# A change to a kernel

A Trainium2 kernel in Tile. Each change is traced through the code before it is run; then its result is given, and at the end why.

## The inputs

From the reference program:

~~~python
kernel_name = 'mk_decoder_preln_d1_seqx_r8_2b5367'
~~~

The reference program's inputs, by name, type and shape:

~~~text
x: float32 [16, 64, 512]
ctx_4096: float32 [16, 64, 512]
mask_1x1xSxS2_ff0: float32 [1, 1, 64, 64]
L0_xattn_Wq: float32 [4096, 512]
L0_xattn_Wk: float32 [1024, 512]
L0_xattn_Wv: float32 [1024, 512]
L0_xattn_Wo: float32 [512, 4096]
L0_xattn_q_norm_w: float32 [128]
L0_xattn_k_norm_w: float32 [128]
L0_ffn_gate_w: float32 [16, 512]
L0_ffn_bias: float32 [16]
L0_ffn_Wg: float32 [16, 256, 512]
L0_ffn_Wu: float32 [16, 256, 512]
L0_ffn_Wd: float32 [16, 512, 256]
L0_ffn_Sg: float32 [256, 512]
L0_ffn_Su: float32 [256, 512]
L0_ffn_Sd: float32 [512, 256]
~~~

## The kernel

This version passes the check below.

~~~python
from contextlib import ExitStack
import concourse.bass as bass
import concourse.tile as tile
from concourse import mybir
from concourse._compat import with_exitstack
from concourse.masks import make_identity, make_upper_triangular
F32 = mybir.dt.float32
I32 = mybir.dt.int32
AF = mybir.ActivationFunctionType
ALU = mybir.AluOpType
AX = mybir.AxisListType
P = 128
N, C, L = 16, 64, 512
NT = N * C // P
DC = L // P
KVH, GRP, HD = 8, 4, 128
E, FI = 16, 256
TOPK = 4
LH = L // 2
LE = 8
GE = 4
EPS = 1e-5
RB = NT
NB = 47
SURE = 32
WB = 4
ROUND = float(3 << 22)
@with_exitstack
def decoder_layer(
    ctx: ExitStack,
    tc: tile.TileContext,
    x: bass.AP,
    ctxt: bass.AP,
    mask: bass.AP,
    wq: bass.AP,
    wk: bass.AP,
    wv: bass.AP,
    wo: bass.AP,
    qw: bass.AP,
    kw: bass.AP,
    gate: bass.AP,
    bias: bass.AP,
    wg: bass.AP,
    wu: bass.AP,
    wd: bass.AP,
    sg: bass.AP,
    su: bass.AP,
    sd: bass.AP,
    halves: bass.AP,
    blocks: bass.AP,
    before: bass.AP,
    out: bass.AP,
):
    nc = tc.nc
    V, S, T, G = nc.vector, nc.scalar, nc.tensor, nc.gpsimd
    const = ctx.enter_context(tc.tile_pool(name="const", bufs=1))
    keep = ctx.enter_context(tc.tile_pool(name="keep", bufs=1))
    small = ctx.enter_context(tc.tile_pool(name="small", bufs=4))
    heads = ExitStack()
    kvp = heads.enter_context(tc.tile_pool(name="kvp", bufs=1))
    wqp = heads.enter_context(tc.tile_pool(name="wqp", bufs=2))
    psum = ctx.enter_context(tc.tile_pool(name="psum", bufs=3, space=bass.MemoryType.PSUM))
    def bank(tag, bufs):
        return psum.tile([P, 512], F32, tag=tag, name=tag, bufs=bufs)
    def mm_bank():
        return bank("mm", 3)
    def tr_bank():
        return bank("tr", 2)
    def sc_bank():
        return bank("sc", 3)
    xnT = keep.tile([P, DC, NT * P], F32, tag="xnT", name="xnT")
    acc = keep.tile([P, NT, L], F32, tag="acc", name="acc")
    kT = kvp.tile([P, KVH, NT * P], F32, tag="kT", name="kT")
    v = kvp.tile([P, NT, KVH * HD], F32, tag="v", name="v")
    dram = ctx.enter_context(tc.tile_pool(name="dram", bufs=1, space=bass.MemoryType.DRAM))
    rows_d = dram.tile([NT * P + P, L], F32, tag="rows", name="rows_d")
    sums_d = dram.tile([NT * P + P, L], F32, tag="sums", name="sums_d")
    p1 = ExitStack()
    one = p1.enter_context(tc.tile_pool(name="one", bufs=1))
    two = p1.enter_context(tc.tile_pool(name="two", bufs=2))
    xs = one.tile([P, N, LH], F32, tag="xs", name="xs")
    xf = one.tile([P, N * LH], F32, tag="xn", name="xf")
    xn = xf.rearrange("p (n l) -> p n l", n=N)
    xg = xf.rearrange("p (g n e) -> p g n e", n=N, e=LE)
    wk_sb = one.tile([P, DC, KVH * HD], F32, tag="wk", name="wk_sb")
    wv_sb = one.tile([P, DC, KVH * HD], F32, tag="wv", name="wv_sb")
    ctx_tiles = {}
    def load_ctx(i):
        ct = two.tile([P, DC, P], F32, tag="ctx", name="ct")
        nc.sync.dma_start(ct, ctxt[i])
        ctx_tiles[i] = ct
    load_ctx(0)
    for h in range(2):
        cols = slice(h * 512, (h + 1) * 512)
        nc.sync.dma_start(wk_sb[:, :, cols], wk[:, :, cols])
    for q in range(4):
        for h in range(2):
            S.dma_start(
                xs[h * C : (h + 1) * C, 4 * q : 4 * q + 4, :],
                x[4 * q : 4 * q + 4, :, h * LH : (h + 1) * LH].rearrange("n c l -> c n l"),
            )
    load_ctx(1)
    for h in range(2):
        cols = slice(h * 512, (h + 1) * 512)
        nc.sync.dma_start(wv_sb[:, :, cols], wv[:, :, cols])
    ident = const.tile([P, P], F32, tag="ident", name="ident")
    make_identity(nc, ident)
    halves_sb = const.tile([P, P], F32, tag="halves", name="halves_sb")
    G.dma_start(halves_sb, halves)
    blocks_sb = const.tile([P, P], F32, tag="blocks", name="blocks_sb")
    G.dma_start(blocks_sb, blocks)
    before_sb = const.tile([P, E, E], F32, tag="before", name="before_sb")
    G.dma_start(before_sb, before.partition_broadcast(P))
    mask_sb = const.tile([P, C], F32, tag="mask", name="mask_sb")
    for h in range(2):
        G.dma_start(mask_sb[h * C : (h + 1) * C, :], mask)
    qw_sb = const.tile([P, 1], F32, tag="qw", name="qw_sb")
    G.dma_start(qw_sb, qw)
    kw_sb = const.tile([P, 1], F32, tag="kw", name="kw_sb")
    G.dma_start(kw_sb, kw)
    gate_sb = const.tile([P, DC, E], F32, tag="gate", name="gate_sb")
    G.dma_start(gate_sb, gate)
    bias_sb = const.tile([P, E], F32, tag="bias", name="bias_sb")
    G.dma_start(bias_sb, bias.partition_broadcast(P))
    eps_sb = const.tile([P, 1], F32, tag="eps", name="eps_sb")
    V.memset(eps_sb, EPS)
    wq_tiles = {}
    def load_wq(g):
        w = wqp.tile([P, DC, GRP * HD], F32, tag="wq", name="wq_sb")
        nc.sync.dma_start(w, wq[g])
        wq_tiles[g] = w
    def split_norm(dst_of, src):
        st = small.tile([P, N, 6], F32, tag="st", name="st", bufs=1)
        mv = small.tile([P, N, 2], F32, tag="mv", name="mv", bufs=1)
        for n in range(N):
            V.bn_stats(st[:, n, :], src[:, n, :])
            V.bn_aggr(mv[:, n, :], st[:, n, :])
        mh = small.tile([P, N], F32, tag="mh", name="mh", bufs=1)
        V.tensor_copy(mh, mv[:, :, 0])
        pm = tr_bank()
        T.matmul(pm[:, :N], halves_sb, mh, start=True, stop=True)
        mean = small.tile([P, N], F32, tag="mean", name="mean", bufs=1)
        V.tensor_copy(mean, pm[:, :N])
        dev = small.tile([P, N], F32, tag="dev", name="dev", bufs=1)
        V.tensor_sub(dev, mh, mean)
        V.tensor_mul(dev, dev, dev)
        V.tensor_add(dev, dev, mv[:, :, 1])
        pv = tr_bank()
        T.matmul(pv[:, :N], halves_sb, dev, start=True, stop=True)
        std = small.tile([P, N], F32, tag="std", name="std", bufs=1)
        S.activation(std, pv[:, :N], AF.Sqrt, bias=eps_sb)
        rstd = small.tile([P, N], F32, tag="rstd", name="rstd", bufs=1)
        V.reciprocal(rstd, std)
        for n in range(N):
            dst = dst_of(n)
            row = src[:, n, :]
            if len(dst.shape) == 3:
                row = row.rearrange("p (g e) -> p g e", e=LE)
            V.tensor_scalar(
                dst, row, mean[:, n : n + 1], rstd[:, n : n + 1], ALU.subtract, ALU.mult
            )
    def keys_values(i):
        ct = ctx_tiles.pop(i)
        if i + 2 < NT:
            load_ctx(i + 2)
        kraw = two.tile([P, KVH, HD], F32, tag="kraw", name="kraw")
        ss = small.tile([P, KVH], F32, tag="ss", name="ss")
        for h in range(2):
            kp = mm_bank()
            for d in range(DC):
                T.matmul(
                    kp, ct[:, d, :], wk_sb[:, d, h * 512 : (h + 1) * 512],
                    start=(d == 0), stop=(d == DC - 1),
                )
            kh = kraw[:, 4 * h : 4 * h + 4, :]
            S.activation(kh.rearrange("p h d -> p (h d)"), kp, AF.Square)
            V.tensor_reduce(ss[:, 4 * h : 4 * h + 4], kh, AX.X, ALU.add)
            V.tensor_copy(kh.rearrange("p h d -> p (h d)"), kp)
        for h in range(2):
            vp = mm_bank()
            for d in range(DC):
                T.matmul(
                    vp, ct[:, d, :], wv_sb[:, d, h * 512 : (h + 1) * 512],
                    start=(d == 0), stop=(d == DC - 1),
                )
            S.copy(v[:, i, h * 512 : (h + 1) * 512], vp)
        rk = small.tile([P, KVH], F32, tag="rk", name="rk")
        S.activation(rk, ss, AF.Sqrt, bias=eps_sb, scale=1.0 / HD)
        V.reciprocal(rk, rk)
        V.tensor_mul(kraw, kraw, rk.unsqueeze(2).to_broadcast([P, KVH, HD]))
        for h in range(2):
            tp = tr_bank()
            for j in range(4):
                T.transpose(tp[:, j * P : (j + 1) * P], kraw[:, 4 * h + j, :], ident)
            S.activation(
                kT[:, 4 * h : 4 * h + 4, i * P : (i + 1) * P],
                tp.rearrange("p (j t) -> p j t", j=4), AF.Copy, scale=kw_sb,
            )
    def batch_attention(q):
        g0 = q * GE * LE
        def group(g, rows=slice(0, P)):
            return xf[rows, (q * GE + g) * P : (q * GE + g + 1) * P]
        qp = tr_bank()
        for g in range(GE):
            T.transpose(qp[:, g * P : (g + 1) * P], group(g), ident)
        qt = two.tile([P, GE, P], F32, tag="qt1", name="qt1")
        S.copy(qt.rearrange("p g c -> p (g c)"), qp)
        probs = []
        for h in range(2):
            hs = slice(h * C, (h + 1) * C)
            sp = sc_bank()
            for g in range(GE):
                T.matmul(
                    sp[:, g * P : (g + 1) * P], group(g, hs), group(g, hs),
                    start=True, stop=True,
                )
            pr = two.tile([P, GE, P], F32, tag="pr", name="pr", bufs=3)
            V.scalar_tensor_tensor(
                pr, sp.rearrange("p (g m) -> p g m", g=GE), C**-0.5,
                blocks_sb.unsqueeze(1).to_broadcast([P, GE, P]), ALU.mult, ALU.add,
            )
            nm = small.tile([P, GE], F32, tag="nm", name="nm")
            V.tensor_reduce(nm, pr, AX.X, ALU.max, negate=True)
            rs = small.tile([P, GE], F32, tag="rs", name="rs")
            for g in range(GE):
                S.activation(
                    pr[:, g, :], pr[:, g, :], AF.Exp, bias=nm[:, g : g + 1],
                    accum_out=rs[:, g : g + 1],
                )
            V.reciprocal(rs, rs)
            V.tensor_mul(pr, pr, rs.unsqueeze(2).to_broadcast([P, GE, P]))
            probs.append(pr)
        mp = sc_bank()
        for h in range(2):
            tp = tr_bank()
            for g in range(GE):
                T.transpose(tp[:, g * P : (g + 1) * P], probs[h][:, g, :], ident)
            pt = two.tile([P, GE, P], F32, tag="pt1", name="pt1")
            S.copy(pt.rearrange("p g n -> p (g n)"), tp)
            for g in range(GE):
                T.matmul(
                    mp[h * C : (h + 1) * C, g * P : (g + 1) * P],
                    qt[:, g, h * C : (h + 1) * C], pt[:, g, :], start=True, stop=True,
                )
        xv = xs[:, :, g0 : g0 + GE * LE].rearrange("p n (g e) -> p g n e", e=LE)
        V.tensor_add(xv, mp.rearrange("p (g n e) -> p g n e", g=GE, e=LE), xv)
    keys_values(0)
    split_norm(lambda n: xg[:, :, n, :], xs)
    for n in range(N):
        xv = xs[:, n, :].rearrange("p (g e) -> p g e", e=LE)
        G.tensor_add(xv, xv, xg[:, :, n, :])
    keys_values(1)
    for i in range(4):
        batch_attention(2 * i)
        keys_values(i + 2)
        batch_attention(2 * i + 1)
    for h2 in range(2):
        for h in range(2):
            G.dma_start(
                acc[h2 * C : (h2 + 1) * C, :, h * LH : (h + 1) * LH],
                xs[h * C : (h + 1) * C, :, :].rearrange("c (i b) l -> c i b l", b=2)[:, :, h2, :],
            )
    split_norm(lambda n: xn[:, n, :], xs)
    load_wq(0)
    load_wq(1)
    keys_values(6)
    keys_values(7)
    for n0 in range(0, N, 4):
        for k in range(2):
            tp = tr_bank()
            for j in range(4):
                T.transpose(tp[:, j * P : (j + 1) * P], xn[:, n0 + j, k * P : (k + 1) * P], ident)
            for h in range(2):
                src = tp.rearrange("p (j h c) -> p j h c", j=4, h=2)[:, :, h, :]
                dst = xnT[:, 2 * h + k, n0 * C : (n0 + 4) * C].rearrange("p (j c) -> p j c", j=4)
                if h == 0:
                    V.tensor_copy(dst, src)
                else:
                    S.copy(dst, src)
    p1.close()
    work = heads.enter_context(tc.tile_pool(name="work", bufs=2))
    shared = ctx.enter_context(tc.tile_pool(name="shared", bufs=1, side="right"))
    route = ctx.enter_context(tc.tile_pool(name="route", bufs=1, side="right"))
    wo_tiles = {}
    def load_wo(g):
        w = work.tile([P, GRP, L], F32, tag="wo", name="wo_sb")
        nc.sync.dma_start(w, wo[g])
        wo_tiles[g] = w
    q_raw, q_ss, q_rs = {}, {}, {}
    def queries(g, u):
        if u == 0:
            q_ss[g] = small.tile([P, NT, GRP], F32, tag="qss", name="qss", bufs=2)
        w = wq_tiles[g]
        for i in (2 * u, 2 * u + 1):
            qp = mm_bank()
            for d in range(DC):
                T.matmul(
                    qp, xnT[:, d, i * P : (i + 1) * P], w[:, d, :],
                    start=(d == 0), stop=(d == DC - 1),
                )
            raw = work.tile([P, GRP, HD], F32, tag="qraw", name="qraw", bufs=10)
            S.activation(raw.rearrange("p h d -> p (h d)"), qp, AF.Square)
            V.tensor_reduce(q_ss[g][:, i, :], raw, AX.X, ALU.add)
            V.tensor_copy(raw.rearrange("p h d -> p (h d)"), qp)
            q_raw[g, i] = raw
        if u == NT // 2 - 1:
            rs = small.tile([P, NT, GRP], F32, tag="qrs", name="qrs", bufs=2)
            S.activation(rs, q_ss.pop(g), AF.Sqrt, bias=eps_sb, scale=1.0 / HD)
            V.reciprocal(rs, rs)
            q_rs[g] = rs
    def normed_queries(g, i):
        raw = q_raw.pop((g, i))
        V.tensor_mul(raw, raw, q_rs[g][:, i, :].unsqueeze(2).to_broadcast([P, GRP, HD]))
        tp = tr_bank()
        for j in range(GRP):
            T.transpose(tp[:, j * P : (j + 1) * P], raw[:, j, :], ident)
        qt = work.tile([P, 2, GRP, C], F32, tag="qt", name="qt", bufs=3)
        S.activation(
            qt.rearrange("p b h q -> p h b q"),
            tp.rearrange("p (h b q) -> p h b q", h=GRP, b=2), AF.Copy, scale=qw_sb,
        )
        return qt
    def softmaxed(g, u):
        sp = sc_bank()
        for j in range(2):
            i = 2 * u + j
            qt = normed_queries(g, i)
            for hp in range(2):
                for b in range(2):
                    k0 = i * P + b * C
                    at = ((j * 2 + hp) * 2 + b) * C
                    T.matmul(
                        sp[:, at : at + C], qt[:, b, 2 * hp : 2 * hp + 2, :],
                        kT[:, g, k0 : k0 + C], start=True, stop=True,
                    )
        pr = work.tile([P, 8, C], F32, tag="prob", name="prob")
        V.scalar_tensor_tensor(
            pr, sp.rearrange("p (a k) -> p a k", a=8), HD**-0.5,
            mask_sb.unsqueeze(1).to_broadcast([P, 8, C]), ALU.mult, ALU.add,
        )
        mx = small.tile([P, 8], F32, tag="mx", name="mx")
        V.tensor_reduce(mx, pr, AX.X, ALU.max)
        V.tensor_sub(pr, pr, mx.unsqueeze(2).to_broadcast([P, 8, C]))
        S.activation(pr, pr, AF.Exp)
        sm = small.tile([P, 8], F32, tag="sm", name="sm")
        V.tensor_reduce(sm, pr, AX.X, ALU.add)
        V.reciprocal(sm, sm)
        V.tensor_mul(pr, pr, sm.unsqueeze(2).to_broadcast([P, 8, C]))
        return pr
    def attended(g, u, pr):
        tp = tr_bank()
        for a in range(4):
            T.transpose(
                tp[:, a * P : (a + 1) * P], pr[:, 2 * a : 2 * a + 2, :], ident
            )
        pt = work.tile([P, 2, 2 * P], F32, tag="pt", name="pt")
        S.copy(pt.rearrange("p j t -> p (j t)"), tp)
        at = work.tile([P, 2 * GRP, P], F32, tag="at", name="at")
        pv = [sc_bank() for _ in range(2)]
        for j in range(2):
            for b in range(2):
                rows = slice(b * C, (b + 1) * C)
                T.matmul(
                    pv[b][:, j * 256 : (j + 1) * 256],
                    v[rows, 2 * u + j, g * HD : (g + 1) * HD], pt[rows, j, :],
                    start=True, stop=True,
                )
        V.tensor_copy(at[:, :, :C], pv[0].rearrange("p (a q) -> p a q", a=2 * GRP))
        S.copy(at[:, :, C:], pv[1].rearrange("p (a q) -> p a q", a=2 * GRP))
        return at
    def projected(g, u, at):
        w = wo_tiles[g]
        for j in range(2):
            i = 2 * u + j
            op = mm_bank()
            for h in range(GRP):
                T.matmul(
                    op, at[:, j * GRP + h, :], w[:, h, :], start=(h == 0), stop=(h == GRP - 1)
                )
            V.tensor_add(acc[:, i, :], op, acc[:, i, :])
    def normed_tile(i):
        st = small.tile([P, 6], F32, tag="st3", name="st3")
        mv = small.tile([P, 2], F32, tag="mv3", name="mv3")
        V.bn_stats(st, acc[:, i, :])
        V.bn_aggr(mv, st)
        rs = small.tile([P, 1], F32, tag="rs3", name="rs3")
        S.activation(rs, mv[:, 1:2], AF.Sqrt, bias=eps_sb)
        V.reciprocal(rs, rs)
        xm = route.tile([P, L], F32, tag="xm", name="xm", bufs=2)
        V.tensor_scalar(xm, acc[:, i, :], mv[:, 0:1], rs, ALU.subtract, ALU.mult)
        tp = tr_bank()
        for d in range(DC):
            T.transpose(tp[:, d * P : (d + 1) * P], xm[:, d * P : (d + 1) * P], ident)
        S.copy(xnT[:, :, i * P : (i + 1) * P], tp.rearrange("p (d t) -> p d t", d=DC))
        nc.sync.dma_start(rows_d[i * P : (i + 1) * P, :], xm)
    zero_sb = route.tile([P, L], F32, tag="xm", name="zero_sb", bufs=2)
    G.memset(zero_sb, 0.0)
    G.dma_start(sums_d[NT * P :, :], zero_sb)
    G.dma_start(rows_d[NT * P :, :], zero_sb)
    ones_sb = route.tile([P, P], F32, tag="ones", name="ones_sb")
    G.memset(ones_sb, 1.0)
    tri_sb = route.tile([P, P], F32, tag="tri", name="tri_sb")
    make_upper_triangular(nc, tri_sb, diag=False)
    iota_sb = route.tile([P, P], F32, tag="iota", name="iota_sb")
    G.iota(iota_sb, [[1, P]], channel_multiplier=0, allow_small_or_imprecise_dtypes=True)
    region_sb = route.tile([P, E], F32, tag="region", name="region_sb")
    G.iota(region_sb, [[NT * P, E]], channel_multiplier=0, allow_small_or_imprecise_dtypes=True)
    choice_sb = route.tile([P, TOPK, E], F32, tag="choice", name="choice_sb")
    G.iota(choice_sb, [[1, TOPK], [0, E]], channel_multiplier=0, allow_small_or_imprecise_dtypes=True)
    token_sb = route.tile([P, NT], F32, tag="token", name="token_sb")
    G.iota(token_sb, [[P, NT]], base=-NT * P, channel_multiplier=1, allow_small_or_imprecise_dtypes=True)
    part_i = route.tile([P, 1], I32, tag="parti", name="part_i")
    G.iota(part_i, [[0, 1]], channel_multiplier=1)
    owner_i = route.tile([P, 1], I32, tag="owneri", name="owner_i")
    V.tensor_single_scalar(owner_i, part_i, 3, ALU.logical_shift_right)
    first_i = route.tile([P, 1], I32, tag="firsti", name="first_i")
    V.tensor_single_scalar(first_i, part_i, RB - 1, ALU.bitwise_and)
    owner_sb = route.tile([P, 1], F32, tag="owner", name="owner_sb")
    V.tensor_copy(owner_sb, owner_i)
    first_sb = route.tile([P, 1], F32, tag="first", name="first_sb")
    V.tensor_copy(first_sb, first_i)
    V.tensor_scalar_mul(first_sb, first_sb, float(P))
    pad_sb = route.tile([P, 1], F32, tag="pad", name="pad_sb")
    V.tensor_copy(pad_sb, part_i)
    V.tensor_scalar_add(pad_sb, pad_sb, float(NT * P))
    taken = route.tile([P, NT + 1, E], F32, tag="taken", name="taken")
    V.memset(taken[:, 0, :], 0.0)
    def routed(i):
        lp = tr_bank()
        for d in range(DC):
            T.matmul(
                lp[:, :E], xnT[:, d, i * P : (i + 1) * P], gate_sb[:, d, :],
                start=(d == 0), stop=(d == DC - 1),
            )
        sc = route.tile([P, E], F32, tag="rsc", name="rsc", bufs=2)
        S.activation(sc, lp[:, :E], AF.Sigmoid)
        V.tensor_add(sc, sc, bias_sb)
        other = sc.unsqueeze(1).to_broadcast([P, E, E])
        own = sc.unsqueeze(2).to_broadcast([P, E, E])
        gt = route.tile([P, E, E], F32, tag="gt", name="gt", bufs=1)
        eq = route.tile([P, E, E], F32, tag="eq", name="eq", bufs=1)
        rank = route.tile([P, E], F32, tag="rank", name="rank", bufs=2)
        V.tensor_tensor(gt, other, own, ALU.is_gt)
        V.tensor_tensor(eq, other, own, ALU.is_equal)
        V.tensor_mul(eq, eq, before_sb)
        V.tensor_add(gt, gt, eq)
        V.tensor_reduce(rank, gt, AX.X, ALU.add)
        sel = route.tile([P, E], F32, tag="sel", name="sel", bufs=2)
        V.tensor_single_scalar(sel, rank, TOPK - 0.5, ALU.is_lt)
        cw = route.tile([P, E], F32, tag="cw", name="cw", bufs=2)
        den = route.tile([P, 1], F32, tag="den", name="den", bufs=2)
        V.tensor_mul(cw, sel, sc)
        V.tensor_reduce(den, cw, AX.X, ALU.add)
        V.tensor_scalar_add(den, den, 1e-20)
        V.reciprocal(den, den)
        V.tensor_scalar_mul(cw, cw, den)
        V.tensor_add(taken[:, i + 1, :], taken[:, i, :], sel)
        pp = tr_bank()
        T.matmul(pp[:, :E], ones_sb, taken[:, i, :], start=True, stop=False)
        T.matmul(pp[:, :E], tri_sb, sel, start=False, stop=True)
        slot = route.tile([P, E], F32, tag="slot", name="slot", bufs=2)
        V.tensor_add(slot, pp[:, :E], region_sb)
        oh = route.tile([P, TOPK, E], F32, tag="oh", name="oh", bufs=2)
        V.tensor_tensor(oh, rank.unsqueeze(1).to_broadcast([P, TOPK, E]), choice_sb, ALU.is_equal)
        pick = route.tile([P, 2, TOPK, E], F32, tag="pick", name="pick", bufs=2)
        V.tensor_mul(pick[:, 0], oh, slot.unsqueeze(1).to_broadcast([P, TOPK, E]))
        V.tensor_mul(pick[:, 1], oh, cw.unsqueeze(1).to_broadcast([P, TOPK, E]))
        got = route.tile([P, 2, TOPK], F32, tag="got", name="got", bufs=2)
        V.tensor_reduce(got, pick, AX.X, ALU.add)
        col = route.tile([P, TOPK], F32, tag="col", name="col", bufs=2)
        V.tensor_scalar(col, got[:, 0], 1.0 / P, (P - 1) / (2.0 * P), ALU.mult, ALU.subtract)
        V.tensor_scalar(col, col, ROUND, ROUND, ALU.add, ALU.subtract)
        row = route.tile([P, TOPK], F32, tag="row", name="row", bufs=2)
        V.scalar_tensor_tensor(row, col, -float(P), got[:, 0], ALU.mult, ALU.add)
        val = route.tile([P, TOPK], F32, tag="val", name="val", bufs=2)
        V.tensor_scalar(val, row, -1.0, token_sb[:, i : i + 1], ALU.mult, ALU.add)
        for k in range(TOPK):
            at_col = route.tile([P, P], F32, tag="atcol", name="at_col", bufs=4)
            V.tensor_scalar(at_col, iota_sb, col[:, k : k + 1], None, ALU.is_equal)
            at_row = route.tile([P, 2, P], F32, tag="atrow", name="at_row", bufs=4)
            V.tensor_scalar(
                at_row[:, 0], iota_sb, row[:, k : k + 1], val[:, k : k + 1], ALU.is_equal, ALU.mult
            )
            V.tensor_scalar(
                at_row[:, 1], iota_sb, row[:, k : k + 1], got[:, 1, k : k + 1], ALU.is_equal, ALU.mult
            )
            first, last = i == 0 and k == 0, i == NT - 1 and k == TOPK - 1
            T.matmul(
                table[:, : 2 * P], at_col, at_row.rearrange("p s t -> p (s t)"), start=first, stop=last
            )
    shared_w = {}
    def load_shared():
        sw1 = wqp.tile([P, 2, DC, FI], F32, tag="wq", name="sw1")
        sw2 = wqp.tile([P, FI // P, L], F32, tag="wq", name="sw2")
        nc.sync.dma_start(sw1[:, 0], sg)
        nc.sync.dma_start(sw1[:, 1], su)
        nc.sync.dma_start(sw2, sd)
        shared_w[1], shared_w[2] = sw1, sw2
    def shared_hidden(th):
        z = shared.tile([P, FI // P, 512], F32, tag="sz", name="sz", bufs=2)
        sw1 = shared_w[1]
        for ic in range(FI // P):
            ps = [sc_bank() for _ in range(2)]
            for s in range(2):
                for d in range(DC):
                    T.matmul(
                        ps[s], sw1[:, s, d, ic * P : (ic + 1) * P],
                        xnT[:, d, th * 512 : (th + 1) * 512],
                        start=(d == 0), stop=(d == DC - 1),
                    )
            si = shared.tile([P, 512], F32, tag="ssi", name="ssi", bufs=2)
            S.activation(si, ps[0], AF.Silu)
            V.tensor_mul(z[:, ic, :], ps[1], si)
        return z
    def shared_out(th, z, j):
        sw2 = shared_w[2]
        op = mm_bank()
        for ic in range(FI // P):
            T.matmul(
                op, z[:, ic, j * P : (j + 1) * P], sw2[:, ic, :],
                start=(ic == 0), stop=(ic == FI // P - 1),
            )
        i = th * 4 + j
        V.tensor_add(acc[:, i, :], op, acc[:, i, :])
        nc.sync.dma_start(sums_d[i * P : (i + 1) * P, :], acc[:, i, :])
    load_wo(0)
    for u in range(NT // 2):
        queries(0, u)
    late = None
    for g in range(KVH):
        if g + 2 < KVH:
            load_wq(g + 2)
        if g + 1 < KVH:
            load_wo(g + 1)
        else:
            load_shared()
            table = mm_bank()
        for u in range(NT // 2):
            pr = softmaxed(g, u)
            if late is not None:
                projected(*late)
                if late[0] == KVH - 1:
                    for i in (2 * late[1], 2 * late[1] + 1):
                        normed_tile(i)
                        routed(i)
            if g + 1 < KVH:
                queries(g + 1, u)
            late = (g, u, attended(g, u, pr))
    projected(*late)
    for i in (NT - 2, NT - 1):
        normed_tile(i)
    for i in (NT - 2, NT - 1):
        routed(i)
    totals = route.tile([P, E, RB], F32, tag="totals", name="totals")
    V.tensor_copy(totals, taken[:, NT, :].unsqueeze(2).to_broadcast([P, E, RB]))
    np_ = tr_bank()
    T.matmul(np_[:, 0:1], totals.rearrange("p e r -> p (e r)"), ones_sb[:, 0:1], start=True, stop=True)
    used = route.tile([P, 1], F32, tag="used", name="used")
    V.tensor_tensor(used, np_[:, 0:1], first_sb, ALU.is_gt)
    jp = tr_bank()
    T.matmul(jp[:, 0:1], tri_sb, used, start=True, stop=True)
    place = route.tile([P, 1], F32, tag="place", name="place")
    V.tensor_copy(place, jp[:, 0:1])
    chosen = route.tile([P, NB + 1], F32, tag="chosen", name="chosen")
    V.tensor_scalar(chosen, iota_sb[:, : NB + 1], place, used, ALU.is_equal, ALU.mult)
    table_sb = route.tile([P, 2 * P], F32, tag="table", name="table_sb")
    V.tensor_copy(table_sb, table[:, : 2 * P])
    bp = tr_bank()
    T.matmul(bp[:1, 128 : 128 + NB + 1], owner_sb, chosen, start=True, stop=True)
    T.matmul(bp[:1, 192 : 192 + NB + 1], ones_sb[:, 0:1], chosen, start=True, stop=True)
    T.matmul(bp[:, : NB + 1], table_sb[:, :P], chosen, start=True, stop=True)
    T.matmul(bp[:, 64 : 64 + NB + 1], table_sb[:, P:], chosen, start=True, stop=True)
    expert = route.tile([1, NB + 1], F32, tag="expert", name="expert")
    V.tensor_copy(expert, bp[:1, 128 : 128 + NB + 1])
    fresh = route.tile([1, NB + 1], F32, tag="fresh", name="fresh")
    V.memset(fresh, 1.0)
    runs, turns = (t[:, :SURE].rearrange("o (w r) -> o w r", w=WB) for t in (expert, fresh))
    V.tensor_tensor(turns[:, :, 1:], runs[:, :, 1:], runs[:, :, : SURE // WB - 1], ALU.not_equal)
    V.tensor_tensor(
        fresh[:, SURE + WB :], expert[:, SURE + WB :], expert[:, SURE : NB + 1 - WB], ALU.not_equal
    )
    V.tensor_mul(fresh, fresh, bp[:1, 192 : 192 + NB + 1])
    in_use = route.tile([1, 1], F32, tag="inuse", name="in_use")
    V.tensor_reduce(in_use, bp[:1, 192 : 192 + NB + 1], AX.X, ALU.add)
    steer = route.tile([1, 2, NB + 1], I32, tag="steer", name="steer")
    count = route.tile([1, 1], I32, tag="count", name="count")
    V.tensor_copy(count, in_use)
    V.tensor_copy(steer[:, 0, :], expert)
    V.tensor_copy(steer[:, 1, :], fresh)
    idx = route.tile([P, NB + 1], I32, tag="idx", name="idx")
    V.tensor_scalar_add(idx, bp[:, : NB + 1], pad_sb)
    weight = route.tile([P, NB + 1], F32, tag="weight", name="weight")
    V.tensor_copy(weight, bp[:, 64 : 64 + NB + 1])
    for th in range(2):
        z = shared_hidden(th)
        for j in range(4):
            shared_out(th, z, j)
    heads.close()
    moe = ctx.enter_context(tc.tile_pool(name="moe", bufs=2))
    w1_tiles = [moe.tile([P, 2, DC, FI], F32, tag=f"w1{b}", name="w1", bufs=1) for b in range(WB)]
    w2_tiles = [moe.tile([P, FI // P, L], F32, tag=f"w2{b}", name="w2", bufs=1) for b in range(WB)]
    def block(j):
        return SURE // WB * (j % WB) + j // WB if j < SURE else j
    def load_expert(j):
        b = block(j)
        e = nc.sync.value_load(steer[0:1, 0, b : b + 1], min_val=0, max_val=E - 1)
        new = nc.sync.value_load(steer[0:1, 1, b : b + 1], min_val=0, max_val=1)
        for dst, src in (
            (w1_tiles[j % WB][:, 0], wg), (w1_tiles[j % WB][:, 1], wu), (w2_tiles[j % WB], wd),
        ):
            nc.sync.dma_start(
                dst, src[bass.ds(e, 1)].rearrange("o p c f -> p (o c) f"), cond=(new != 0)
            )
    def gathered(j):
        b = block(j)
        xg = moe.tile([P, L], F32, tag="xg", name="xg", bufs=6)
        G.indirect_dma_start(
            xg, None, rows_d, bass.IndirectOffsetOnAxis(idx[:, b : b + 1], axis=0)
        )
        return xg
    def rows_turned(xg):
        tp = tr_bank()
        for d in range(DC):
            T.transpose(tp[:, d * P : (d + 1) * P], xg[:, d * P : (d + 1) * P], ident)
        xt = moe.tile([P, DC, P], F32, tag="xt", name="xt", bufs=3)
        S.copy(xt.rearrange("p d t -> p (d t)"), tp)
        return xt
    def hidden(j, xt):
        hp = sc_bank()
        for d in range(DC):
            T.matmul(
                hp, xt[:, d, :], w1_tiles[j % WB][:, :, d, :], start=(d == 0), stop=(d == DC - 1)
            )
        z = moe.tile([P, FI], F32, tag="z", name="z", bufs=3)
        S.activation(z, hp[:, :FI], AF.Silu)
        V.tensor_mul(z, hp[:, FI:], z)
        return z
    def hidden_turned(z):
        tp = tr_bank()
        for c in range(FI // P):
            T.transpose(tp[:, c * P : (c + 1) * P], z[:, c * P : (c + 1) * P], ident)
        zt = moe.tile([P, FI // P, P], F32, tag="zt", name="zt", bufs=3)
        V.tensor_copy(zt.rearrange("p c t -> p (c t)"), tp[:, :FI])
        return zt
    def combined(j, zt):
        b = block(j)
        op = mm_bank()
        for c in range(FI // P):
            T.matmul(
                op, zt[:, c, :], w2_tiles[j % WB][:, c, :], start=(c == 0), stop=(c == FI // P - 1)
            )
        y = moe.tile([P, L], F32, tag="y", name="y", bufs=6)
        S.activation(y, op, AF.Copy, scale=weight[:, b : b + 1])
        G.indirect_dma_start(
            sums_d, bass.IndirectOffsetOnAxis(idx[:, b : b + 1], axis=0), y, None,
            bounds_check=NT * P + P - 1, oob_is_err=True, compute_op=ALU.add,
        )
    AHEAD = 4
    for j in range(WB - 1):
        load_expert(j)
    xgs = {j: gathered(j) for j in range(AHEAD)}
    xts = {0: rows_turned(xgs.pop(0))}
    zs = {}
    for j in range(SURE + 1):
        if j + AHEAD < SURE + 2:
            xgs[j + AHEAD] = gathered(j + AHEAD)
        if j + 1 < SURE:
            xts[j + 1] = rows_turned(xgs.pop(j + 1))
        zt = hidden_turned(zs.pop(j - 1)) if j > 0 else None
        if j < SURE:
            zs[j] = hidden(j, xts.pop(j))
        if zt is not None:
            combined(j - 1, zt)
        if j + WB - 1 < SURE + WB:
            load_expert(j + WB - 1)
    blocks_used = nc.values_load(
        count[0:1, 0:1],
        engines=[mybir.EngineType.PE, mybir.EngineType.DVE, mybir.EngineType.Activation, mybir.EngineType.Pool],
        min_val=SURE, max_val=NB,
    )
    for j0 in range(SURE, NB, 2):
        pair = [j for j in (j0, j0 + 1) if j < NB]
        for j in (j0 + 2, j0 + 3):
            if j < NB:
                xgs[j] = gathered(j)
        with tc.If(blocks_used > j0):
            xts = [rows_turned(xgs.pop(j)) for j in pair]
            zs = [hidden(j, xt) for j, xt in zip(pair, xts)]
            for j, z in zip(pair, zs):
                combined(j, hidden_turned(z))
        for j in (j0 + WB, j0 + WB + 1):
            if j < NB:
                load_expert(j)
    for i in range(NT):
        (nc.sync, S)[i % 2].dma_start(out[i * P : (i + 1) * P, :], sums_d[i * P : (i + 1) * P, :])
def kernel(**inputs):
    import numpy as np
    import concourse.bacc as bacc
    from concourse.bass_utils import run_bass_kernel_spmd
    def given(name):
        return np.asarray(inputs[name])
    def chunked(w, parts=None):
        w = w.reshape(parts or 1, -1, w.shape[-1] // P, P).transpose(0, 3, 2, 1)
        return w if parts else w[0]
    wo = given("L0_xattn_Wo").reshape(L, KVH, GRP, HD).transpose(1, 3, 2, 0)
    at = np.arange(P)
    laid = {
        "x": given("x"),
        "ctxt": chunked(given("ctx_4096").reshape(N * C, L), NT),
        "mask": given("mask_1x1xSxS2_ff0").reshape(C, C),
        "wq": chunked(given("L0_xattn_Wq"), KVH),
        "wk": chunked(given("L0_xattn_Wk")),
        "wv": chunked(given("L0_xattn_Wv")),
        "wo": wo,
        "qw": given("L0_xattn_q_norm_w").reshape(HD, 1),
        "kw": given("L0_xattn_k_norm_w").reshape(HD, 1),
        "gate": chunked(given("L0_ffn_gate_w")),
        "bias": given("L0_ffn_bias"),
        "wg": chunked(given("L0_ffn_Wg"), E),
        "wu": chunked(given("L0_ffn_Wu"), E),
        "wd": chunked(given("L0_ffn_Wd"), E),
        "sg": chunked(given("L0_ffn_Sg")),
        "su": chunked(given("L0_ffn_Su")),
        "sd": chunked(given("L0_ffn_Sd")),
        "halves": np.where(at[:, None] % C == at[None, :] % C, 0.5, 0.0).astype(np.float32),
        "blocks": np.where(at[:, None] % LE == at[None, :] % LE, 0.0, -1e30).astype(np.float32),
        "before": (np.arange(E)[None, :] < np.arange(E)[:, None]).astype(np.float32),
    }
    nc = bacc.Bacc("TRN2", target_bir_lowering=False, num_devices=1)
    arrays, args = {}, []
    for name, a in laid.items():
        a = np.ascontiguousarray(a)
        arrays[f"in_{name}_dram"] = a
        args.append(
            nc.dram_tensor(f"in_{name}_dram", a.shape, mybir.dt.from_np(a.dtype), kind="ExternalInput").ap()
        )
    args.append(nc.dram_tensor("out_0_dram", (N * C, L), F32, kind="ExternalOutput").ap())
    with tile.TileContext(nc) as tc:
        decoder_layer(tc, *args)
    r = run_bass_kernel_spmd(nc, [arrays], core_ids=[0])
    return r.results[0]["out_0_dram"].reshape(N, C, L)
~~~

## The check

Each version is built for the chip and then run in the instruction-level simulator with its race detector on. The run must end, and the outputs must be finite and agree with the reference within bounds. A version can fail by a data race, a semaphore race, a deadlock, NaN or inf, wrong values, a read of memory that it has not written, or a refusal by the build. The simulator fills memory that was never written with NaN and refuses most reads of bytes that still belong to an earlier tile. Tile gives a tile its slot at its first write; tiles of one tag take their slots in the order in which the code first writes them, while other ready work may be reordered; a deadlock over slots is found when the kernel is built. The race detector takes semaphore waits and drains, with what follows from them, as order. Queue order serves between TensorE's matmuls and transposes, except in the row-tile case below; on another engine it does not order a compute instruction's write after an earlier compute instruction's read, whatever the distance. It also counts as data races, when nothing orders them, two engines on one PSUM bank and 32-partition quadrant, reads included; two matmuls from different row tiles of one tiling mode into one bank and quadrant; and two Pool instructions in which different Q7 cores both read or both write the same 16 partitions, the cores being counted from each operand's start partition. A wait on an engine's compute instruction covers its earlier compute instructions. Most reads of SBUF or PSUM bytes last written under another tensor's name are refused, padding included.

## Change 1, to the kernel above

~~~diff
--- before.py
+++ after.py
@@ -56,9 +56,9 @@
     const = ctx.enter_context(tc.tile_pool(name="const", bufs=1))
     keep = ctx.enter_context(tc.tile_pool(name="keep", bufs=1))
     small = ctx.enter_context(tc.tile_pool(name="small", bufs=4))
+    wqp = ctx.enter_context(tc.tile_pool(name="wqp", bufs=2))
     heads = ExitStack()
     kvp = heads.enter_context(tc.tile_pool(name="kvp", bufs=1))
-    wqp = heads.enter_context(tc.tile_pool(name="wqp", bufs=2))
     psum = ctx.enter_context(tc.tile_pool(name="psum", bufs=3, space=bass.MemoryType.PSUM))
     def bank(tag, bufs):
         return psum.tile([P, 512], F32, tag=tag, name=tag, bufs=bufs)
@@ -512,7 +512,7 @@
             S.activation(si, ps[0], AF.Silu)
             V.tensor_mul(z[:, ic, :], ps[1], si)
         return z
-    def shared_out(th, z, j):
+    def shared_out(th, z, j, queue):
         sw2 = shared_w[2]
         op = mm_bank()
         for ic in range(FI // P):
@@ -522,7 +522,11 @@
             )
         i = th * 4 + j
         V.tensor_add(acc[:, i, :], op, acc[:, i, :])
-        nc.sync.dma_start(sums_d[i * P : (i + 1) * P, :], acc[:, i, :])
+        queue.dma_start(sums_d[i * P : (i + 1) * P, :], acc[:, i, :])
+    def shared_half(th, queue):
+        z = shared_hidden(th)
+        for j in range(4):
+            shared_out(th, z, j, queue)
     load_wo(0)
     for u in range(NT // 2):
         queries(0, u)
@@ -577,7 +581,10 @@
     runs, turns = (t[:, :SURE].rearrange("o (w r) -> o w r", w=WB) for t in (expert, fresh))
     V.tensor_tensor(turns[:, :, 1:], runs[:, :, 1:], runs[:, :, : SURE // WB - 1], ALU.not_equal)
     V.tensor_tensor(
-        fresh[:, SURE + WB :], expert[:, SURE + WB :], expert[:, SURE : NB + 1 - WB], ALU.not_equal
+        fresh[:, SURE : SURE + 1], expert[:, SURE : SURE + 1], expert[:, SURE - 1 : SURE], ALU.not_equal
+    )
+    V.tensor_tensor(
+        fresh[:, SURE + 2 :], expert[:, SURE + 2 :], expert[:, SURE : NB - 1], ALU.not_equal
     )
     V.tensor_mul(fresh, fresh, bp[:1, 192 : 192 + NB + 1])
     in_use = route.tile([1, 1], F32, tag="inuse", name="in_use")
@@ -591,22 +598,21 @@
     V.tensor_scalar_add(idx, bp[:, : NB + 1], pad_sb)
     weight = route.tile([P, NB + 1], F32, tag="weight", name="weight")
     V.tensor_copy(weight, bp[:, 64 : 64 + NB + 1])
-    for th in range(2):
-        z = shared_hidden(th)
-        for j in range(4):
-            shared_out(th, z, j)
+    shared_half(0, nc.sync)
     heads.close()
     moe = ctx.enter_context(tc.tile_pool(name="moe", bufs=2))
     w1_tiles = [moe.tile([P, 2, DC, FI], F32, tag=f"w1{b}", name="w1", bufs=1) for b in range(WB)]
     w2_tiles = [moe.tile([P, FI // P, L], F32, tag=f"w2{b}", name="w2", bufs=1) for b in range(WB)]
     def block(j):
         return SURE // WB * (j % WB) + j // WB if j < SURE else j
+    def buffer(j):
+        return j % WB if j < SURE else (WB - 1, 0)[j % 2]
     def load_expert(j):
         b = block(j)
         e = nc.sync.value_load(steer[0:1, 0, b : b + 1], min_val=0, max_val=E - 1)
         new = nc.sync.value_load(steer[0:1, 1, b : b + 1], min_val=0, max_val=1)
         for dst, src in (
-            (w1_tiles[j % WB][:, 0], wg), (w1_tiles[j % WB][:, 1], wu), (w2_tiles[j % WB], wd),
+            (w1_tiles[buffer(j)][:, 0], wg), (w1_tiles[buffer(j)][:, 1], wu), (w2_tiles[buffer(j)], wd),
         ):
             nc.sync.dma_start(
                 dst, src[bass.ds(e, 1)].rearrange("o p c f -> p (o c) f"), cond=(new != 0)
@@ -629,7 +635,7 @@
         hp = sc_bank()
         for d in range(DC):
             T.matmul(
-                hp, xt[:, d, :], w1_tiles[j % WB][:, :, d, :], start=(d == 0), stop=(d == DC - 1)
+                hp, xt[:, d, :], w1_tiles[buffer(j)][:, :, d, :], start=(d == 0), stop=(d == DC - 1)
             )
         z = moe.tile([P, FI], F32, tag="z", name="z", bufs=3)
         S.activation(z, hp[:, :FI], AF.Silu)
@@ -647,7 +653,7 @@
         op = mm_bank()
         for c in range(FI // P):
             T.matmul(
-                op, zt[:, c, :], w2_tiles[j % WB][:, c, :], start=(c == 0), stop=(c == FI // P - 1)
+                op, zt[:, c, :], w2_tiles[buffer(j)][:, c, :], start=(c == 0), stop=(c == FI // P - 1)
             )
         y = moe.tile([P, L], F32, tag="y", name="y", bufs=6)
         S.activation(y, op, AF.Copy, scale=weight[:, b : b + 1])
@@ -659,6 +665,7 @@
     for j in range(WB - 1):
         load_expert(j)
     xgs = {j: gathered(j) for j in range(AHEAD)}
+    shared_half(1, G)
     xts = {0: rows_turned(xgs.pop(0))}
     zs = {}
     for j in range(SURE + 1):
@@ -671,26 +678,31 @@
             zs[j] = hidden(j, xts.pop(j))
         if zt is not None:
             combined(j - 1, zt)
-        if j + WB - 1 < SURE + WB:
+        if j + WB - 1 <= SURE + 1:
             load_expert(j + WB - 1)
     blocks_used = nc.values_load(
         count[0:1, 0:1],
-        engines=[mybir.EngineType.PE, mybir.EngineType.DVE, mybir.EngineType.Activation, mybir.EngineType.Pool],
+        engines=[
+            mybir.EngineType.PE, mybir.EngineType.DVE, mybir.EngineType.Activation,
+            mybir.EngineType.Pool, mybir.EngineType.SP,
+        ],
         min_val=SURE, max_val=NB,
     )
-    for j0 in range(SURE, NB, 2):
+    def further(j0):
         pair = [j for j in (j0, j0 + 1) if j < NB]
-        for j in (j0 + 2, j0 + 3):
-            if j < NB:
-                xgs[j] = gathered(j)
+        after = [j for j in (j0 + 2, j0 + 3) if j < NB]
         with tc.If(blocks_used > j0):
             xts = [rows_turned(xgs.pop(j)) for j in pair]
+            for j in after:
+                xgs[j] = gathered(j)
             zs = [hidden(j, xt) for j, xt in zip(pair, xts)]
             for j, z in zip(pair, zs):
                 combined(j, hidden_turned(z))
-        for j in (j0 + WB, j0 + WB + 1):
-            if j < NB:
-                load_expert(j)
+            if after:
+                for j in after:
+                    load_expert(j)
+                further(j0 + 2)
+    further(SURE)
     for i in range(NT):
         (nc.sync, S)[i % 2].dma_start(out[i * P : (i + 1) * P, :], sums_d[i * P : (i + 1) * P, :])
 def kernel(**inputs):
~~~

### Trace

1. Hunks in order.
- `wqp` moves from `heads` to `ctx`, entered before `kvp`: two slots of 8 KiB.
- `shared_out` takes a queue, and `shared_half` wraps it.
- The `fresh` flags for blocks 32 and up are recomputed.
- The shared expert is split: half 0 runs before `heads.close()`, half 1 after the first gathers, on `G`.
- `buffer(j)` replaces `j % WB` in the loads, `hidden` and `combined`.
- The last main-loop load becomes `j + WB - 1 <= SURE + 1`.
- SP also receives `blocks_used`.
- The tail becomes nested `If`s through `further`, with gathers and expert loads inside them.

2. Is the pool order still a stack, and is there room? The SBUF order is const, keep, small, wqp, kvp, then one/two (closed), then work. `heads.close()` frees work and kvp, which lie above wqp. Before that call the set of live pools is the same as before, so the peak there is unchanged. After it, moe holds 32 (w1) + 16 (w2) + 12 (xg) + 6 (xt) + 3 (z) + 3 (zt) + 12 (y) = 84 KiB. wqp's 16 KiB replaces nothing larger than the freed 64 KiB of kvp and the roughly 58 KiB of work. Space closes.

3. Do `sw1` and `sw2` survive until `shared_half(1, G)`? Their last writes are in `load_shared`. No later `wq` tile takes their slots, and the pool now lives in `ctx`. `z` and `ssi` are in `shared`, also `ctx`. The bytes are owned and written.

4. Does the half-1 store to `sums_d` come before the scatter-adds? `shared_half(1, G)` stands before the loop, and the first `combined(0, ...)` is at trip j=1. Both name the tile `sums_d`, and the scatter's access pattern is the whole tile, so Tile orders them by a semaphore wait. That matters: the DMA page of the Trainium skill says that one queue does not order an accumulate after an earlier DMA. The store is plain fp32 from SBUF, legal on the Pool queue. `acc[:, i, :]` is written by VectorE just before it, which is tracked.

5. PSUM in half 1: two `sc` tiles per `ic` out of three, and one `mm` per output. `table` was copied into `table_sb` earlier, so its `mm` slot can be released. The half-1 chain needs no xg slot, and four gathers fit in six. No slot cycle appears.

6. The flags. `fresh[:, 32:33]` compares expert 32 with expert 31. `fresh[:, 34:48]` has 14 elements, against `expert[:, 32:46]`, also 14. `fresh[33]` stays 1 from the memset. All are multiplied by the in-use row. The operands of the comparisons are fp32 SBUF rows on partition 0, which is legal.

7. Buffers. For j<32 it is `j % 4`. For j=32 `(3, 0)[0]` gives 3, for 33 it is 0, for 34 it is 3, for 35 it is 0. The predecessor of 32 in buffer 3 is trip 31, and `block(31)` = 8*3 + 7 = 31, so the comparison names the right predecessor. The predecessor of 33 in buffer 0 is trip 28, `block(28)` = 7; its flag is always 1 if used. Blocks from 34 compare two back, which is also right.

8. When is each buffer overwritten? The first trip, j=0, runs `load_expert(3)` into buffer 3, which is unused. In a middle trip, j=10, `combined(9)` finishes buffer 1 and then `load_expert(13)` writes buffer 1. Good.

9. Last trips:
- j=28: `hidden(28)`, `combined(27)`, then `load_expert(31)` writes buffer 3. Good.
- j=29: `hidden(29)`, `combined(28)`, then `load_expert(32)` writes `buffer(32)` = 3. Buffer 3 holds block 31's weights, and `hidden(31)` is only issued at j=31, `combined(31)` at j=32.
- j=30: `load_expert(33)` writes buffer 0, whose last reader `combined(28)` was at j=29. Good.

So block 31's weights are overwritten before use.

10. Does anything rescue block 31? Tile preserves program dependencies: `hidden(31)` reads after the later write, so it is ordered and there is no race report. `cond=(new != 0)` skips the copy only if expert 32 equals expert 31, or if block 32 is unused. There are 4096 assignments; with 16 experts partly filling their last block, around 40 blocks are used, so block 32 is very likely in use. Whether it starts another expert depends on the drawn routing: about 15 of 39 neighbouring pairs differ. If it does, up to 128 rows receive another expert's MLP output, finite and plainly wrong. The input values are not printed.

11. The nested tail. `further(32)` pops 32 and 33, which the main loop gathered (j + 4 < 34). It gathers 34 and 35, computes, loads 34 and 35 after the last reads of buffers 3 and 0, and then nests. `further(46)` has pair [46], an empty `after`, and ends. A used block j0+2 implies used > j0, so skipped loads are never needed. An odd unused second block has weight 0 and pad-row indices from `pad_sb`, with finite old weights. SP holds the predicate, and the sync loads inside need it. `xts` and `zs` are local to `further`. The depth is eight; the Trainium skill does not say of a nesting limit.

12. Weighing. The one fault found is the early `load_expert(32)` into buffer 3. It is certain in program order on every schedule, but visible only if experts 31 and 32 differ. It would give finite wrong values, with no race and no stall. The nested `If`s are a lesser risk. The forecast is wrong values, with real doubt because equal neighbouring experts would hide the fault.

Verdict before the run: it gives wrong values (chance of passing: 42 in 100).

### Result

The version deadlocked.

~~~text
DeadlockException: Deadlock detected!
Tile xg_6638 (needed by I-6623, BassTileConditionalBlock from kernel.py::694) is waiting for a slot of tag 'xg' (without tag= or offset=, a tile's tag is its name) of pool 'moe' (bufs=6); only 4 of that tag's slots are held (by xg_6313, xg_6366, xg_6531, xg_6535), but this control-flow block can't start until as many are free as its body uses.
If the tiles on a line above must be live at the same time, raise bufs= for their tag or give some of them another tag.
  line 750, in kernel: with tile.TileContext(nc) as tc:
~~~

## Trying a fix

The message says that block I-6623 cannot start: its body needs xg_6638, and four of the six 'xg' slots are held. Only `with tc.If(blocks_used > j0):` builds such blocks. The held tiles are likely gathers 32 to 35, and I-6623 likely `further(34)`. A pair gathered outside an If and read inside it stays held until that If ends. The change nests the rest of the tail there, so no pair is released before the innermost end: 32 to 46 makes 15 tiles, against `bufs=6`. The repair must supply `NB - SURE` slots; this keeps each gather one pair ahead, which gathering inside its own If would lose. Step 9 found a second fault, still present: `load_expert(32)` in trip 29 overwrites block 31's buffer 3. It must follow `combined(31)`, in trip 32.

~~~diff
--- before.py
+++ after.py
@@ -620,5 +620,5 @@
     def gathered(j):
         b = block(j)
-        xg = moe.tile([P, L], F32, tag="xg", name="xg", bufs=6)
+        xg = moe.tile([P, L], F32, tag="xg", name="xg", bufs=NB - SURE)
         G.indirect_dma_start(
             xg, None, rows_d, bass.IndirectOffsetOnAxis(idx[:, b : b + 1], axis=0)
@@ -679,6 +679,8 @@
         if zt is not None:
             combined(j - 1, zt)
-        if j + WB - 1 <= SURE + 1:
+        if j + WB - 1 < SURE or j + WB - 1 == SURE + 1:
             load_expert(j + WB - 1)
+        if j == SURE:
+            load_expert(j)
     blocks_used = nc.values_load(
         count[0:1, 0:1],
~~~

Fifteen slots hold gathers 32 to 46 together, so each nested block finds room for its body. The pool `moe` grows from 84 to 102 KiB; with about 85 KiB in the other live pools this stays below 208 KiB. The other tags of which the tail makes new tiles have no tile that crosses into a nested If, so their slots come free. Block 32 now loads after block 31's last read. The remaining doubt is the build's handling of eight nested Ifs and the registers of their loads. Chance of passing: 74 in 100.

The patched version passed the check.

The run confirms that the slot deadlock is gone; the patched version was not run on a chip. The patch cures the fault for the check and gives up `moe` space: nine more `xg` slots, 18 KiB. "must supply `NB - SURE` slots" is too strong: tiles made once outside every `If` and rewritten should do. Which `If` is I-6623 and which gathers hold the four slots was inferred; no printed line names them. The moved `load_expert(SURE)` was not tested alone.

## Why change 1 failed

The deciding rule is in the message: a control-flow block "can't start until as many are free as its body uses". A tile made outside an `If` and read inside it keeps its slot until that `If` ends. Before the change the gathers stood outside the `If`s and no `If` held another, so a pair's slots came free before later pairs needed them.

The second fault's rule is program order: an expert load may be written only after the last reader of its buffer. Before the change `load_expert(j + WB - 1)` followed `combined(j - 1)`, and both named the same buffer.

On a chip. The build stops while the instructions are being ordered, so no program exists and nothing reaches a chip.

The trace in hindsight. Step 11 went wrong: "It gathers 34 and 35, computes, loads 34 and 35 after the last reads of buffers 3 and 0, and then nests." It followed data and weight buffers but never counted the `xg` slots, although an `If` is scheduled as a discrete unit. `bufs=6`, the 13 gathers inside the outermost body and the two made before it were all printed. Step 5 counted `xg` only for the first four gathers.

Step 9's finding holds in the code, but no run shows its effect: the build stopped before any values, and the patched version moves that load. Step 12 ranked it first, though a build deadlock precedes any values. Step 10's "about 15 of 39" rests on no printed routing.

To carry over. When tile allocations move into nested `tc.If` bodies, count per tag the tiles that the whole body makes, nested bodies included, and add the slots held by tiles made outside it, whether it reads them or not. If the sum is within `bufs`, the body can start.
